# Work moved between engines (key shift and residual add on GpSimd, some images on full fp32 matmuls), with a new PSUM bank plan, a new instruction order and a pair-major x layout

A Trainium2 kernel in raw Bass, reviewed for correctness before it was run.

## The reference

~~~python
import numpy as np
import jax
import jax.numpy as jnp
def _softmax(x, axis=-1):
    return jax.nn.softmax(x, axis=axis)
def _gelu(x):
    return jax.nn.gelu(x, approximate=True)
def _silu(x):
    return jax.nn.silu(x)
def _sigmoid(x):
    return jax.nn.sigmoid(x)
def _layernorm(x, axis=-1, eps=1e-05):
    m = jnp.mean(x, axis=axis, keepdims=True)
    v = jnp.var(x, axis=axis, keepdims=True)
    return (x - m) / jnp.sqrt(v + eps)
def _scatter_add(tgt, idx, src, axis=0):
    return tgt.at[idx].add(src)
def _segment_sum(src, seg, n):
    return jax.ops.segment_sum(src, seg, n)
kernel_name = 'mk_conv_seq_d1_conv_nchw512_r4_563306'
def setup_inputs(seed: int=0):
    np.random.seed(seed)
    _w = jnp.asarray
    def _rec_inputs():
        import jax
        import jax.numpy as jnp
        _gk = jax.random.key(seed)
        x = -0.000125 + 0.9999 * jax.random.normal(jax.random.fold_in(_gk, 1), (16, 128, 16, 16), jnp.float32)
        return x
    x = _rec_inputs()
    def _L0_conv_setup():
        import jax, jax.numpy as jnp
        import numpy as np
        B, C, H, W, HEADS = (16, 128, 16, 16, 8)
        EPS = 1e-05
        key = jax.random.key(seed)
        ks = jax.random.split(key, 5)
        s = C ** (-0.5)
        return {'x': jax.random.normal(ks[0], (B, C, H, W), dtype=jnp.float32), 'Wq': jax.random.normal(ks[1], (C, C), dtype=jnp.float32) * s, 'Wk': jax.random.normal(ks[2], (C, C), dtype=jnp.float32) * s, 'Wv': jax.random.normal(ks[3], (C, C), dtype=jnp.float32) * s, 'Wo': jax.random.normal(ks[4], (C, C), dtype=jnp.float32) * s, 'gamma': jnp.ones((C,), dtype=jnp.float32), 'beta': jnp.zeros((C,), dtype=jnp.float32)}
    _L0_conv_all = _L0_conv_setup()
    _L0_conv_in = {k: v for k, v in _L0_conv_all.items() if k in ('Wq', 'Wk', 'Wv', 'Wo', 'gamma', 'beta')}
    del _L0_conv_all
    return {'x': x, 'L0_conv_Wq': _L0_conv_in['Wq'], 'L0_conv_Wk': _L0_conv_in['Wk'], 'L0_conv_Wv': _L0_conv_in['Wv'], 'L0_conv_Wo': _L0_conv_in['Wo'], 'L0_conv_gamma': _L0_conv_in['gamma'], 'L0_conv_beta': _L0_conv_in['beta']}
def reference(x, L0_conv_Wq, L0_conv_Wk, L0_conv_Wv, L0_conv_Wo, L0_conv_gamma, L0_conv_beta):
    import jax
    import jax.numpy as jnp
    def _L0_conv_ref(x, Wq, Wk, Wv, Wo, gamma, beta):
        import jax, jax.numpy as jnp
        import numpy as np
        B, C, H, W, HEADS = (16, 128, 16, 16, 8)
        EPS = 1e-05
        Bb, Cc, Hh, Ww = x.shape
        d = Cc // HEADS
        n = Hh * Ww
        def proj(Wt):
            return jnp.einsum('oc,bchw->bohw', Wt, x).reshape(Bb, HEADS, d, n)
        q = proj(Wq)
        k = proj(Wk)
        v = proj(Wv)
        k = jax.nn.softmax(k, axis=-2)
        context = jnp.einsum('bhdn,bhen->bhde', k, v)
        out = jnp.einsum('bhdn,bhde->bhen', q, context)
        out = out.reshape(Bb, Cc, Hh, Ww)
        out = jnp.einsum('oc,bchw->bohw', Wo, out)
        y = out + x
        mean = jnp.mean(y, axis=(0, 2, 3), keepdims=True)
        var = jnp.var(y, axis=(0, 2, 3), keepdims=True)
        yn = (y - mean) * jax.lax.rsqrt(var + EPS)
        return yn * gamma[None, :, None, None] + beta[None, :, None, None]
    def _gn(v, G=32, eps=1e-05):
        B_, C_, H_, W_ = v.shape
        g = v.reshape(B_, G, C_ // G, H_, W_)
        m = jnp.mean(g, axis=(2, 3, 4), keepdims=True)
        s = jnp.var(g, axis=(2, 3, 4), keepdims=True)
        return ((g - m) / jnp.sqrt(s + eps)).reshape(v.shape)
    def _ln_c(v, eps=1e-06):
        m = jnp.mean(v, axis=1, keepdims=True)
        s = jnp.var(v, axis=1, keepdims=True)
        return (v - m) / jnp.sqrt(s + eps)
    def _ln_t(v, eps=1e-05):
        m = jnp.mean(v, axis=-1, keepdims=True)
        s = jnp.var(v, axis=-1, keepdims=True)
        return (v - m) / jnp.sqrt(s + eps)
    def _to_tokens(v):
        B_, C_, H_, W_ = v.shape
        return v.reshape(B_, C_, H_ * W_).transpose(0, 2, 1)
    def _from_tokens(t, like):
        B_, C_, H_, W_ = like.shape
        return t.transpose(0, 2, 1).reshape(B_, C_, H_, W_)
    x = _L0_conv_ref(x, L0_conv_Wq, L0_conv_Wk, L0_conv_Wv, L0_conv_Wo, L0_conv_gamma, L0_conv_beta)
    return x
_drawn_inputs = setup_inputs
def setup_inputs(seed=0):
    import zlib
    import numpy as np
    out = dict(_drawn_inputs(seed))
    spreads = {'L0_conv_gamma': (1.0, 0.2), 'L0_conv_beta': (0.0, 0.1)}
    factors = {}
    for name, (base, spread) in spreads.items():
        noise = np.random.default_rng([zlib.crc32(name.encode()), seed]).standard_normal(out[name].shape)
        drawn = base * np.exp(spread * noise) if base else spread * noise
        out[name] = jnp.asarray(drawn.astype(out[name].dtype))
    for name, factor in factors.items():
        out[name] = (out[name] * factor).astype(out[name].dtype)
    return out
~~~

## The kernel before

This version passed the check below.

~~~python
from contextlib import ExitStack
import concourse.bass as bass
from concourse import mybir
ALU = mybir.AluOpType
ACT = mybir.ActivationFunctionType
AX = mybir.AxisListType
F32 = mybir.dt.float32
F32R = mybir.dt.float32r
BF16 = mybir.dt.bfloat16
B = 16
C = 128
N = 256
HEADS = 8
D = C // HEADS
CH = N // 128
T = 32
PAIRS = B // 2
PN = 2 * N
EPS = 1e-5
KV_BANK = [1, 0, 2, 3, 5, 6, 0, 1, 2, 3, 6, 7, 0, 1, 6, 7]
CT_BANK = {0: 4, 2: 1, 4: 4, 6: 3, 8: 2, 10: 0, 12: 5, 14: 4}
A_BANK = {0: 5, 2: 2, 4: 5, 6: 4, 8: 1, 10: 1, 12: 6, 14: 3}
Y_BANK = {0: 3, 2: 3, 4: 2, 6: 6, 8: 7, 10: 2, 12: 7, 14: 5}
SPLIT_BY_VECTOR = 0
COUNTS = 8
COPIED = 10
WHOLE = ()
WARM_UP = 7
STORES = [
    (0, 1, [("vector", 0, 1)]),
    (4, 6, [("vector", 4, 6)]),
    (1, 2, [("vector", 1, 2)]),
    (8, 12, [("vector", 8, 10), ("scalar", 10, 12)]),
    (2, 4, [("vector", 2, 4)]),
    (12, 16, [("vector", 12, 14), ("vector", 14, 16)]),
    (6, 8, [("scalar", 6, 8)]),
]
def attention_batchnorm(nc: bass.Bass, x, w, affine, out):
    with ExitStack() as ctx:
        def sb(name, shape, dt=F32):
            return ctx.enter_context(nc.sbuf_tensor(name, shape, dt))
        def ps(name, shape, dt=F32):
            return ctx.enter_context(nc.psum_tensor(name, shape, dt))
        def sem(name):
            return ctx.enter_context(nc.semaphore(name))
        w_sb = sb("w_sb", [C, 5 * C])
        wkv = w_sb[:, 0:2 * C]
        wq = w_sb[:, 2 * C:3 * C]
        woT = w_sb[:, 3 * C:4 * C]
        woT_turned = w_sb[:, 4 * C:5 * C]
        wkv_hi = sb("wkv_hi", [C, 2 * C], F32R)
        wkv_lo = sb("wkv_lo", [C, 2 * C], F32R)
        same_head = sb("same_head", [C, C])
        two_blocks = sb("two_blocks", [C, 2 * T])
        head_mask = sb("head_mask", [C, T])
        identity = sb("identity", [C, 2, C], BF16)
        gamma_beta = sb("gamma_beta", [C, 2])
        x_sb = sb("x_sb", [C, PAIRS, PN])
        y_sb = sb("y_sb", [C, PAIRS, PN])
        x_hi = sb("x_hi", [C, B, N], F32R)
        x_lo = sb("x_lo", [C, B, N], F32R)
        k_max = sb("k_max", [128, B, CH * HEADS])
        probs = sb("probs", [128, B * CH, C])
        k_sum = sb("k_sum", [128, B, CH * HEADS])
        k_inv = sb("k_inv", [128, B, CH * HEADS])
        v_sb = sb("v_sb", [128, B * CH, C])
        ct_sb = sb("ct_sb", [C, B, T])
        u_sb = sb("u_sb", [C, B, C])
        a_hi = sb("a_hi", [C, B, C], F32R)
        a_lo = sb("a_lo", [C, B, C], F32R)
        stats = sb("stats", [C, COUNTS * 6])
        mean_var = sb("mean_var", [C, 2])
        eps = sb("eps", [C, 1])
        std = sb("std", [C, 1])
        rstd = sb("rstd", [C, 1])
        mean_gamma = sb("mean_gamma", [C, 1])
        scale = sb("scale", [C, 1])
        shift = sb("shift", [C, 1])
        banks = ps("banks", [128, 8, 512])
        wkv_landed = sem("wkv_landed")
        wqo_landed = sem("wqo_landed")
        affine_landed = sem("affine_landed")
        x_landed = [sem(f"x_landed{i}") for i in range(8)]
        mask_step = sem("mask_step")
        consts_ready = sem("consts_ready")
        w_hi_ready = sem("w_hi_ready")
        w_lo_ready = sem("w_lo_ready")
        x_hi_ready = sem("x_hi_ready")
        x_lo_ready = sem("x_lo_ready")
        lo_by_vector = sem("lo_by_vector")
        kv_ready = sem("kv_ready")
        max_ready = sem("max_ready")
        shift_ready = sem("shift_ready")
        exp_ready = sem("exp_ready")
        sum_ready = sem("sum_ready")
        inv_ready = sem("inv_ready")
        probs_ready = sem("probs_ready")
        v_ready = sem("v_ready")
        ct_ready = sem("ct_ready")
        ct_masked = sem("ct_masked")
        u_ready = sem("u_ready")
        u_copied = sem("u_copied")
        a_ready = sem("a_ready")
        a_hi_ready = sem("a_hi_ready")
        a_lo_ready = sem("a_lo_ready")
        y_ready = sem("y_ready")
        y_copied = sem("y_copied")
        y_counted = sem("y_counted")
        aggregated = sem("aggregated")
        rstd_ready = sem("rstd_ready")
        mean_gamma_ready = sem("mean_gamma_ready")
        affine_ready = sem("affine_ready")
        std_ready = sem("std_ready")
        out_by_vector = sem("out_by_vector")
        out_by_scalar = sem("out_by_scalar")
        stored = sem("stored")
        PIECES = [(0, 1), (1, 2), (2, 4), (4, 6), (6, 8), (8, 10), (10, 12), (12, 16)]
        x_view = x_sb[:, :, :].rearrange("c p (b n) -> c (p b) n", n=N)
        y_view = y_sb[:, :, :].rearrange("c p (b n) -> c (p b) n", n=N)
        def piece_of(image):
            return next(i for i, (lo, hi) in enumerate(PIECES) if lo <= image < hi)
        def kv_ps(lo, hi):
            if hi - lo == 1:
                return banks[:, KV_BANK[lo], :].rearrange("n (g c) -> n g c", g=CH)
            return banks[:, KV_BANK[lo]:KV_BANK[lo + 1] + 1:KV_BANK[lo + 1] - KV_BANK[lo], :].rearrange(
                "n i (g c) -> n (i g) c", g=CH)
        def ct_ps(lo, hi):
            return banks[:, CT_BANK[lo], 0:(hi - lo) * T]
        def u_banks(lo, hi):
            return [CT_BANK[lo]] if hi - lo == 1 else sorted((CT_BANK[lo], A_BANK[lo]))
        def u_ps(lo, hi):
            used = u_banks(lo, hi)
            if hi - lo == 1:
                return banks[:, used[0]:used[0] + 1, 2 * T:2 * T + C]
            return banks[:, used[0]:used[1] + 1:used[1] - used[0], 2 * T:2 * T + C]
        def a_ps(lo, hi):
            return banks[:, A_BANK[lo], 0:(hi - lo) * C].rearrange("c (b o) -> c b o", o=C)
        def y_ps(lo, hi):
            first = lo if lo in Y_BANK else lo - 1
            return banks[:, Y_BANK[first], (lo - first) * N:(hi - first) * N].rearrange("c (b n) -> c b n", n=N)
        def y_source(lo, hi):
            return y_view[:, lo:hi, :] if hi <= COPIED else y_ps(lo, hi)
        def sync_program(sp):
            for i, (lo, hi) in enumerate(PIECES):
                sp.dma_start(x_view[:, lo:hi, :], x[:, lo:hi, :]).then_inc(x_landed[i], 16)
                if i == 4:
                    sp.dma_start(w_sb[:, 2 * C:5 * C], w[:, 2 * C:5 * C]).then_inc(wqo_landed, 16)
            sp.dma_start(gamma_beta[:, :], affine).then_inc(affine_landed, 16)
            vector_steps = scalar_steps = 0
            for lo, hi, made_by in STORES:
                for engine, _, _ in made_by:
                    if engine == "vector":
                        vector_steps += 1
                        sp.wait_ge(out_by_vector, vector_steps)
                    else:
                        scalar_steps += 1
                        sp.wait_ge(out_by_scalar, scalar_steps)
                sp.dma_start(out[:, lo:hi, :], y_view[:, lo:hi, :]).then_inc(stored, 16)
            sp.wait_ge(stored, 16 * len(STORES))
        def gpsimd_program(pool):
            nc.gpsimd.memset(same_head[:, :], 1.0).then_inc(mask_step, 1)
            nc.gpsimd.memset(identity[:, :, :], 0.0).then_inc(mask_step, 1)
            pool.wait_ge(mask_step, 2)
            blocks = same_head[:, :].rearrange("p (h d) -> p h d", d=D)
            nc.gpsimd.affine_select(out=blocks, in_=blocks, compare_op=ALU.is_ge, fill=0.0, base=0,
                                    pattern=[[-D, HEADS], [0, D]], channel_multiplier=1).then_inc(mask_step, 1)
            pool.wait_ge(mask_step, 3)
            nc.gpsimd.affine_select(out=blocks, in_=blocks, compare_op=ALU.is_ge, fill=0.0, base=D - 1,
                                    pattern=[[D, HEADS], [0, D]], channel_multiplier=-1).then_inc(mask_step, 1)
            pool.wait_ge(mask_step, 4)
            nc.gpsimd.tensor_tensor(two_blocks[:, :], same_head[:, 0:2 * T], same_head[:, 2 * T:4 * T],
                                    ALU.add).then_inc(mask_step, 1)
            pool.wait_ge(mask_step, 5)
            nc.gpsimd.tensor_tensor(head_mask[:, :], two_blocks[:, 0:T], two_blocks[:, T:2 * T],
                                    ALU.add).then_inc(consts_ready, 1)
            nc.gpsimd.affine_select(out=identity[:, :, :], in_=identity[:, :, :], compare_op=ALU.not_equal,
                                    fill=1.0, base=0, pattern=[[0, 2], [-1, C]],
                                    channel_multiplier=1).then_inc(consts_ready, 1)
            def split_lo(lo, hi):
                pool.wait_ge(x_hi_ready, hi)
                nc.gpsimd.tensor_tensor(x_lo[:, lo:hi, :], x_view[:, lo:hi, :], x_hi[:, lo:hi, :].bitcast(F32),
                                        ALU.subtract).then_inc(x_lo_ready, hi - lo)
            def normalise(lo, hi):
                pool.wait_ge(inv_ready, hi)
                inv = k_inv[:, lo:hi, :].rearrange("n i (g o) -> n (i g) o", o=1)
                heads = probs[:, CH * lo:CH * hi].rearrange("n g (h d) -> n (g h) d", d=D)
                nc.gpsimd.tensor_tensor(heads, heads, inv.to_broadcast([128, (hi - lo) * CH * HEADS, D]),
                                        ALU.mult).then_inc(probs_ready, hi - lo)
            split_lo(0, 1)
            split_lo(1, 2)
            split_lo(2, 3)
            split_lo(3, 4)
            split_lo(4, 6)
            normalise(0, 1)
            split_lo(6, 7)
            split_lo(7, 8)
            normalise(1, 2)
            split_lo(8, 9)
            split_lo(9, 10)
            split_lo(10, 12)
            split_lo(12, 13)
            normalise(2, 4)
            normalise(4, 6)
            split_lo(13, 14)
            split_lo(14, 16)
            normalise(6, 8)
            normalise(8, 10)
            normalise(10, 12)
            normalise(12, 14)
            normalise(14, 16)
        def scalar_program(act):
            act.dma_start(w_sb[:, 0:2 * C], w[:, 0:2 * C]).then_inc(wkv_landed, 16)
            def split_hi(lo, hi):
                act.wait_ge(x_landed[piece_of(hi - 1)], 16)
                nc.scalar.activation(x_hi[:, lo:hi, :], x_view[:, lo:hi, :], ACT.Copy).then_inc(x_hi_ready, hi - lo)
            def exponentials(lo, hi):
                act.wait_ge(shift_ready, hi)
                chunks = probs[:, CH * lo:CH * hi]
                nc.scalar.activation(chunks, chunks, ACT.Exp).then_inc(exp_ready, hi - lo)
            def copy_values(lo, hi):
                act.wait_ge(shift_ready, hi)
                nc.scalar.activation(v_sb[:, CH * lo:CH * hi], kv_ps(lo, hi)[:, :, C:2 * C],
                                     ACT.Copy).then_inc(v_ready, hi - lo)
            def copy_u(lo, hi):
                act.wait_ge(u_ready, hi)
                nc.scalar.activation(u_sb[:, lo:hi, :], u_ps(lo, hi), ACT.Copy).then_inc(u_copied, hi - lo)
            def split_a_hi(lo, hi):
                act.wait_ge(a_ready, hi)
                nc.scalar.activation(a_hi[:, lo:hi, :], a_ps(lo, hi), ACT.Copy).then_inc(a_hi_ready, hi - lo)
            def copy_y(lo, hi):
                act.wait_ge(y_ready, hi)
                nc.scalar.activation(y_view[:, lo:hi, :], y_ps(lo, hi), ACT.Copy).then_inc(y_copied, hi - lo)
            split_hi(0, 1)
            split_hi(1, 2)
            split_hi(2, 3)
            split_hi(3, 4)
            split_hi(4, 6)
            exponentials(0, 1)
            copy_values(0, 1)
            copy_values(1, 2)
            exponentials(1, 2)
            split_hi(6, 7)
            split_hi(7, 8)
            split_hi(8, 9)
            copy_values(2, 4)
            exponentials(2, 4)
            split_hi(9, 10)
            copy_values(4, 6)
            split_hi(10, 12)
            exponentials(4, 6)
            split_hi(12, 13)
            split_hi(13, 14)
            copy_values(6, 8)
            exponentials(6, 8)
            split_hi(14, 16)
            copy_values(8, 10)
            exponentials(8, 10)
            copy_u(0, 2)
            copy_values(10, 12)
            copy_u(2, 4)
            exponentials(10, 12)
            split_a_hi(0, 2)
            copy_y(0, 2)
            split_a_hi(2, 4)
            copy_u(4, 6)
            copy_values(12, 14)
            exponentials(12, 14)
            copy_u(6, 8)
            copy_u(8, 10)
            exponentials(14, 16)
            split_a_hi(4, 6)
            copy_values(14, 16)
            split_a_hi(6, 8)
            split_a_hi(8, 10)
            copy_y(2, 4)
            copy_y(4, 6)
            copy_y(6, 8)
            copy_y(8, 10)
            copy_u(10, 12)
            copy_u(12, 14)
            copy_u(14, 16)
            split_a_hi(10, 12)
            split_a_hi(12, 14)
            split_a_hi(14, 16)
            act.wait_ge(aggregated, 1)
            nc.scalar.activation(std[:, :], mean_var[:, 1:2], ACT.Sqrt, bias=eps[:, 0:1]).then_inc(std_ready, 1)
            act.wait_ge(affine_ready, 2)
            for engine, lo, hi in (step for _, _, made_by in STORES for step in made_by):
                if engine == "scalar":
                    nc.scalar.activation(y_view[:, lo:hi, :], y_source(lo, hi), ACT.Identity,
                                         bias=shift[:, 0:1], scale=scale[:, 0:1]).then_inc(out_by_scalar, 1)
        def vector_program(dve):
            nc.vector.memset(eps[:, :], EPS)
            dve.wait_ge(wkv_landed, 16)
            nc.vector.tensor_copy(wkv_hi[:, :], wkv).then_inc(w_hi_ready, 1)
            dve.wait_ge(w_hi_ready, 1)
            nc.vector.tensor_tensor(wkv_lo[:, :], wkv, wkv_hi[:, :].bitcast(F32), ALU.subtract).then_inc(w_lo_ready, 1)
            def split_lo(lo, hi):
                dve.wait_ge(x_hi_ready, hi)
                nc.vector.tensor_tensor(x_lo[:, lo:hi, :], x_view[:, lo:hi, :], x_hi[:, lo:hi, :].bitcast(F32),
                                        ALU.subtract).then_inc(lo_by_vector, hi - lo)
            def keys(lo, hi):
                return kv_ps(lo, hi)[:, :, 0:C].rearrange("n g (h d) -> n g h d", d=D)
            def largest_keys(lo, hi):
                dve.wait_ge(kv_ready, hi)
                nc.vector.tensor_reduce(k_max[:, lo:hi, :], keys(lo, hi), AX.X, ALU.max).then_inc(max_ready, hi - lo)
            def shift_keys(lo, hi):
                dve.wait_ge(max_ready, hi)
                largest = k_max[:, lo:hi, :].rearrange("n i (g h o) -> n (i g) h o", g=CH, o=1)
                nc.vector.tensor_tensor(probs[:, CH * lo:CH * hi].rearrange("n g (h d) -> n g h d", d=D),
                                        keys(lo, hi), largest.to_broadcast([128, (hi - lo) * CH, HEADS, D]),
                                        ALU.subtract).then_inc(shift_ready, hi - lo)
            def sum_heads(lo, hi):
                dve.wait_ge(exp_ready, hi)
                nc.vector.tensor_reduce(k_sum[:, lo:hi, :],
                                        probs[:, CH * lo:CH * hi].rearrange("n g (h d) -> n (g h) d", d=D),
                                        AX.X, ALU.add).then_inc(sum_ready, hi - lo)
            def invert_sums(lo, hi):
                dve.wait_ge(sum_ready, hi)
                nc.vector.reciprocal(k_inv[:, lo:hi, :], k_sum[:, lo:hi, :]).then_inc(inv_ready, hi - lo)
            def mask_context(lo, hi):
                dve.wait_ge(ct_ready, hi)
                if lo == 0:
                    dve.wait_ge(consts_ready, 2)
                mask = head_mask[:, :].rearrange("e (o d) -> e o d", o=1).to_broadcast([C, hi - lo, T])
                nc.vector.tensor_tensor(ct_sb[:, lo:hi], ct_ps(lo, hi).rearrange("e (b d) -> e b d", d=T),
                                        mask, ALU.mult).then_inc(ct_masked, hi - lo)
            def split_a_lo(lo, hi):
                dve.wait_ge(a_hi_ready, hi)
                nc.vector.tensor_tensor(a_lo[:, lo:hi, :], a_ps(lo, hi), a_hi[:, lo:hi, :].bitcast(F32),
                                        ALU.subtract).then_inc(a_lo_ready, hi - lo)
            def count_y(lo, hi, slot):
                if hi <= COPIED:
                    dve.wait_ge(y_copied, hi)
                else:
                    dve.wait_ge(y_ready, hi)
                nc.vector.bn_stats(stats[:, slot * 6:(slot + 1) * 6],
                                   y_source(lo, hi).rearrange("c b n -> c (b n)")).then_inc(y_counted, 1)
            largest_keys(0, 1)
            shift_keys(0, 1)
            largest_keys(1, 2)
            shift_keys(1, 2)
            sum_heads(0, 1)
            invert_sums(0, 1)
            largest_keys(2, 4)
            sum_heads(1, 2)
            shift_keys(2, 4)
            invert_sums(1, 2)
            largest_keys(4, 6)
            shift_keys(4, 6)
            sum_heads(2, 4)
            largest_keys(6, 8)
            invert_sums(2, 4)
            mask_context(0, 2)
            shift_keys(6, 8)
            sum_heads(4, 6)
            largest_keys(8, 10)
            invert_sums(4, 6)
            shift_keys(8, 10)
            largest_keys(10, 12)
            mask_context(2, 4)
            shift_keys(10, 12)
            sum_heads(6, 8)
            sum_heads(8, 10)
            mask_context(4, 6)
            invert_sums(6, 8)
            invert_sums(8, 10)
            split_a_lo(0, 2)
            sum_heads(10, 12)
            largest_keys(12, 14)
            invert_sums(10, 12)
            count_y(0, 2, 0)
            shift_keys(12, 14)
            split_a_lo(2, 4)
            mask_context(6, 8)
            largest_keys(14, 16)
            mask_context(8, 10)
            shift_keys(14, 16)
            sum_heads(12, 14)
            mask_context(10, 12)
            invert_sums(12, 14)
            sum_heads(14, 16)
            split_a_lo(4, 6)
            invert_sums(14, 16)
            split_a_lo(6, 8)
            split_a_lo(8, 10)
            count_y(2, 4, 1)
            count_y(4, 6, 2)
            count_y(6, 8, 3)
            mask_context(12, 14)
            mask_context(14, 16)
            count_y(8, 10, 4)
            split_a_lo(10, 12)
            split_a_lo(12, 14)
            split_a_lo(14, 16)
            count_y(10, 12, 5)
            count_y(12, 14, 6)
            count_y(14, 16, 7)
            dve.wait_ge(y_counted, COUNTS)
            nc.vector.bn_aggr(mean_var[:, :], stats[:, :]).then_inc(aggregated, 1)
            dve.wait_ge(aggregated, 1)
            dve.wait_ge(affine_landed, 16)
            nc.vector.tensor_tensor(mean_gamma[:, :], mean_var[:, 0:1], gamma_beta[:, 0:1],
                                    ALU.mult).then_inc(mean_gamma_ready, 1)
            dve.wait_ge(std_ready, 1)
            nc.vector.reciprocal(rstd[:, :], std[:, :]).then_inc(rstd_ready, 1)
            dve.wait_ge(rstd_ready, 1)
            nc.vector.tensor_tensor(scale[:, :], rstd[:, :], gamma_beta[:, 0:1], ALU.mult).then_inc(affine_ready, 1)
            dve.wait_ge(mean_gamma_ready, 1)
            nc.vector.scalar_tensor_tensor(out=shift[:, :], in0=mean_gamma[:, :], scalar=rstd[:, 0:1],
                                           in1=gamma_beta[:, 1:2], op0=ALU.mult, op1=ALU.subtract,
                                           reverse1=True).then_inc(affine_ready, 1)
            dve.wait_ge(affine_ready, 2)
            for engine, lo, hi in (step for _, _, made_by in STORES for step in made_by):
                if engine == "vector":
                    nc.vector.tensor_scalar(y_view[:, lo:hi, :], y_source(lo, hi), scale[:, 0:1], shift[:, 0:1],
                                            ALU.mult, ALU.add).then_inc(out_by_vector, 1)
        def tensor_program(pe):
            def wait_for_low(images):
                if images <= SPLIT_BY_VECTOR:
                    pe.wait_ge(lo_by_vector, images)
                else:
                    pe.wait_ge(x_lo_ready, images - SPLIT_BY_VECTOR)
            def project(image):
                if image in WHOLE:
                    pe.wait_ge(wkv_landed, 16)
                    pe.wait_ge(x_landed[piece_of(image)], 16)
                    for g in range(CH):
                        last = nc.tensor.matmul(kv_ps(image, image + 1)[:, g, :], x_view[:, image, g * 128:(g + 1) * 128],
                                                wkv, start=g == 0, stop=True, skip_group_check=True)
                    last.then_inc(kv_ready, 1)
                    return
                pe.wait_ge(w_hi_ready, 1)
                pe.wait_ge(x_hi_ready, image + 1)
                def pass_over(xs, ws, start, stop):
                    for g in range(CH):
                        last = nc.tensor.matmul(kv_ps(image, image + 1)[:, g, :], xs[:, image, g * 128:(g + 1) * 128],
                                                ws[:, :], start=start and g == 0, stop=stop, skip_group_check=True)
                    return last
                pass_over(x_hi, wkv_hi, True, False)
                pe.wait_ge(w_lo_ready, 1)
                pass_over(x_hi, wkv_lo, False, False)
                wait_for_low(image + 1)
                pass_over(x_lo, wkv_hi, False, True).then_inc(kv_ready, 1)
            def context(lo, hi):
                pe.wait_ge(probs_ready, hi)
                pe.wait_ge(v_ready, hi)
                for image in range(lo, hi):
                    ct = ct_ps(lo, hi)[:, (image - lo) * T:(image - lo + 1) * T]
                    for g in range(CH):
                        for t in range(0, C, T):
                            to = (t + (image - lo) * T) % C
                            last = nc.tensor.matmul(ct[to:to + T, :], v_sb[:, image * CH + g, t:t + T],
                                                    probs[:, image * CH + g, t:t + T], start=(g == 0),
                                                    stop=(g == CH - 1), tile_position=(0, to), skip_group_check=True)
                last.then_inc(ct_ready, hi - lo)
            def times_wo(lo, hi):
                if lo == 0:
                    pe.wait_ge(wqo_landed, 16)
                pe.wait_ge(ct_masked, hi)
                for image in range(lo, hi):
                    u = u_ps(lo, hi)[:, image - lo, :]
                    wo = woT_turned if image > lo else woT
                    for t in range(0, C, T):
                        to = (t - (image - lo) * T) % C
                        last = nc.tensor.matmul(u[to:to + T, :], ct_sb[t:t + T, image, :], wo[t:t + T, :],
                                                start=True, stop=True, tile_position=(t, to), skip_group_check=True)
                last.then_inc(u_ready, hi - lo)
            def times_wq(lo, hi):
                if lo == 0:
                    pe.wait_ge(consts_ready, 2)
                pe.wait_ge(u_copied, hi)
                a = a_ps(lo, hi).rearrange("c b o -> c (b o)")
                nc.tensor.matmul(a, identity[:, 0, :], identity[:, 0:hi - lo, :].rearrange("c b o -> c (b o)"),
                                 start=True, stop=False)
                nc.tensor.matmul(a, wq, u_sb[:, lo:hi, :].rearrange("c b o -> c (b o)"), start=False, stop=True
                                 ).then_inc(a_ready, hi - lo)
            def apply(lo, hi):
                pe.wait_ge(a_hi_ready, hi)
                def pass_over(a, xs, start, stop):
                    for image in range(lo, hi):
                        last = nc.tensor.matmul(y_ps(image, image + 1)[:, 0, :], a[:, image, :], xs[:, image, :],
                                                start=start and image == lo, stop=stop, skip_group_check=True)
                    return last
                if any(image in WHOLE for image in range(lo, hi)):
                    pe.wait_ge(x_hi_ready, hi)
                    wait_for_low(hi)
                pass_over(a_hi, x_hi, True, False)
                pass_over(a_hi, x_lo, False, False)
                pe.wait_ge(a_lo_ready, hi)
                pass_over(a_lo, x_hi, False, True).then_inc(y_ready, hi - lo)
            zeros = nc.const_aps.tensor(0.0, [128, 128], F32)
            for _ in range(WARM_UP):
                nc.tensor.matmul(banks[:, 7, 0:128], zeros, zeros, start=True, stop=True)
            project(0)
            project(1)
            project(2)
            project(3)
            project(4)
            project(5)
            pe.wait_ge(v_ready, 2)
            project(6)
            project(7)
            context(0, 2)
            pe.wait_ge(v_ready, 4)
            project(8)
            project(9)
            pe.wait_ge(v_ready, 6)
            project(10)
            project(11)
            pe.wait_ge(v_ready, 8)
            project(12)
            context(2, 4)
            times_wo(0, 2)
            pe.wait_ge(v_ready, 10)
            times_wo(2, 4)
            pe.wait_ge(u_copied, 2)
            context(4, 6)
            times_wq(0, 2)
            pe.wait_ge(u_copied, 4)
            project(13)
            pe.wait_ge(v_ready, 12)
            project(14)
            apply(0, 2)
            project(15)
            times_wq(2, 4)
            times_wo(4, 6)
            pe.wait_ge(y_copied, 2)
            context(6, 8)
            pe.wait_ge(a_lo_ready, 4)
            context(8, 10)
            pe.wait_ge(v_ready, 14)
            context(10, 12)
            pe.wait_ge(u_copied, 6)
            times_wo(6, 8)
            times_wo(8, 10)
            times_wq(4, 6)
            times_wq(6, 8)
            times_wq(8, 10)
            apply(2, 4)
            apply(4, 6)
            pe.wait_ge(v_ready, 16)
            apply(6, 8)
            apply(8, 10)
            context(12, 14)
            context(14, 16)
            times_wo(10, 12)
            pe.wait_ge(y_copied, 8)
            times_wo(12, 14)
            times_wo(14, 16)
            times_wq(10, 12)
            times_wq(12, 14)
            times_wq(14, 16)
            apply(10, 12)
            pe.wait_ge(y_copied, 10)
            apply(12, 14)
            apply(14, 16)
        sync_program(nc.sync)
        gpsimd_program(nc.gpsimd)
        scalar_program(nc.scalar)
        vector_program(nc.vector)
        tensor_program(nc.tensor)
def kernel(x, L0_conv_Wq, L0_conv_Wk, L0_conv_Wv, L0_conv_Wo, L0_conv_gamma, L0_conv_beta):
    import numpy as np
    import concourse.bacc as bacc
    from concourse.bass_utils import run_bass_kernel_spmd
    x = np.asarray(x)
    shape = x.shape
    arrays = {
        "x_dram": np.ascontiguousarray(x.reshape(B, C, N).transpose(1, 0, 2)),
        "w_dram": np.concatenate([np.asarray(L0_conv_Wk).T, np.asarray(L0_conv_Wv).T,
                                  np.asarray(L0_conv_Wq), np.asarray(L0_conv_Wo).T,
                                  np.roll(np.asarray(L0_conv_Wo).T, T, axis=0)], axis=1),
        "affine_dram": np.stack([np.asarray(L0_conv_gamma), np.asarray(L0_conv_beta)], axis=1),
    }
    nc = bacc.Bacc("TRN2", target_bir_lowering=False, num_devices=1)
    args = [nc.dram_tensor(n, a.shape, mybir.dt.from_np(a.dtype), kind="ExternalInput").ap()
            for n, a in arrays.items()]
    args.append(nc.dram_tensor("out_dram", (C, B, N), F32, kind="ExternalOutput").ap())
    attention_batchnorm(nc, *args)
    result = run_bass_kernel_spmd(nc, [arrays], core_ids=[0])
    return result.results[0]["out_dram"].transpose(1, 0, 2).reshape(shape)
~~~

## The change

The change rebalances the five engines of the fused attention and batch-norm kernel. Images 0, 2 and 3 are projected with one fp32 matmul pass instead of three split passes, and pair 1 is also applied in fp32, so images 2 and 3 need no high/low split. GpSimd subtracts the key maximum for pairs 5 and 6 from an SBUF copy, and adds x for pairs 1, 3 and 4 in place of the identity matmul. The PSUM banks are reassigned, every compute engine's program is reordered to match, and x is stored pair-major in DRAM.

~~~diff
--- before.py
+++ after.py
@@ -16,17 +16,21 @@
 T = 32
 PAIRS = B // 2
 PN = 2 * N
 EPS = 1e-5
-KV_BANK = [1, 0, 2, 3, 5, 6, 0, 1, 2, 3, 6, 7, 0, 1, 6, 7]
-CT_BANK = {0: 4, 2: 1, 4: 4, 6: 3, 8: 2, 10: 0, 12: 5, 14: 4}
-A_BANK = {0: 5, 2: 2, 4: 5, 6: 4, 8: 1, 10: 1, 12: 6, 14: 3}
-Y_BANK = {0: 3, 2: 3, 4: 2, 6: 6, 8: 7, 10: 2, 12: 7, 14: 5}
-SPLIT_BY_VECTOR = 0
+KV_BANK = [0, 1, 2, 3, 4, 5, 0, 1, 2, 3, 4, 5, 0, 1, 2, 3]
+CT_BANK = {0: 6, 2: 6, 4: 4, 6: 7, 8: 1, 10: 5, 12: 7, 14: 0}
+A_BANK = {0: 7, 2: 5, 4: 3, 6: 6, 8: 2, 10: 4, 12: 6, 14: 1}
+Y_BANK = {0: 5, 2: 0, 4: 4, 6: 1, 8: 6, 10: 5, 12: 2, 14: 7}
+SPLIT_BY_VECTOR = 2
 COUNTS = 8
 COPIED = 10
-WHOLE = ()
+WHOLE = (0, 2, 3)
 WARM_UP = 7
+UNSPLIT = (2, 3)
+APPLIED_WHOLE = (1,)
+X_BY_GPSIMD = (1, 3, 4)
+SHIFTED_BY_GPSIMD = (5, 6)
 STORES = [
     (0, 1, [("vector", 0, 1)]),
     (4, 6, [("vector", 4, 6)]),
     (1, 2, [("vector", 1, 2)]),
@@ -59,15 +63,17 @@
         y_sb = sb("y_sb", [C, PAIRS, PN])
         x_hi = sb("x_hi", [C, B, N], F32R)
         x_lo = sb("x_lo", [C, B, N], F32R)
         k_max = sb("k_max", [128, B, CH * HEADS])
+        k_sb = sb("k_sb", [128, B * CH, C])
         probs = sb("probs", [128, B * CH, C])
         k_sum = sb("k_sum", [128, B, CH * HEADS])
         k_inv = sb("k_inv", [128, B, CH * HEADS])
         v_sb = sb("v_sb", [128, B * CH, C])
         ct_sb = sb("ct_sb", [C, B, T])
         u_sb = sb("u_sb", [C, B, C])
         a_hi = sb("a_hi", [C, B, C], F32R)
+        a_sb = sb("a_sb", [C, B, C])
         a_lo = sb("a_lo", [C, B, C], F32R)
         stats = sb("stats", [C, COUNTS * 6])
         mean_var = sb("mean_var", [C, 2])
         eps = sb("eps", [C, 1])
@@ -90,8 +96,10 @@
         lo_by_vector = sem("lo_by_vector")
         kv_ready = sem("kv_ready")
         max_ready = sem("max_ready")
         shift_ready = sem("shift_ready")
+        keys_copied = sem("keys_copied")
+        shifted_by_pool = sem("shifted_by_pool")
         exp_ready = sem("exp_ready")
         sum_ready = sem("sum_ready")
         inv_ready = sem("inv_ready")
         probs_ready = sem("probs_ready")
@@ -104,8 +112,9 @@
         a_hi_ready = sem("a_hi_ready")
         a_lo_ready = sem("a_lo_ready")
         y_ready = sem("y_ready")
         y_copied = sem("y_copied")
+        x_added = sem("x_added")
         y_counted = sem("y_counted")
         aggregated = sem("aggregated")
         rstd_ready = sem("rstd_ready")
         mean_gamma_ready = sem("mean_gamma_ready")
@@ -116,10 +125,22 @@
         stored = sem("stored")
         PIECES = [(0, 1), (1, 2), (2, 4), (4, 6), (6, 8), (8, 10), (10, 12), (12, 16)]
         x_view = x_sb[:, :, :].rearrange("c p (b n) -> c (p b) n", n=N)
         y_view = y_sb[:, :, :].rearrange("c p (b n) -> c (p b) n", n=N)
+        def in_memory(lo, hi):
+            if hi - lo == 1:
+                return x[lo // 2, :, lo % 2 * N:(lo % 2 + 1) * N]
+            return x[lo // 2:hi // 2].rearrange("p c n -> c p n")
+        def in_sbuf(lo, hi):
+            if hi - lo == 1:
+                return x_sb[:, lo // 2, lo % 2 * N:(lo % 2 + 1) * N]
+            return x_sb[:, lo // 2:hi // 2, :]
         def piece_of(image):
             return next(i for i, (lo, hi) in enumerate(PIECES) if lo <= image < hi)
+        def by_gpsimd(images):
+            return sum(i // 2 in SHIFTED_BY_GPSIMD for i in range(images))
+        def split(images):
+            return sum(i not in UNSPLIT for i in range(images))
         def kv_ps(lo, hi):
             if hi - lo == 1:
                 return banks[:, KV_BANK[lo], :].rearrange("n (g c) -> n g c", g=CH)
             return banks[:, KV_BANK[lo]:KV_BANK[lo + 1] + 1:KV_BANK[lo + 1] - KV_BANK[lo], :].rearrange(
@@ -134,16 +155,18 @@
                 return banks[:, used[0]:used[0] + 1, 2 * T:2 * T + C]
             return banks[:, used[0]:used[1] + 1:used[1] - used[0], 2 * T:2 * T + C]
         def a_ps(lo, hi):
             return banks[:, A_BANK[lo], 0:(hi - lo) * C].rearrange("c (b o) -> c b o", o=C)
+        def split_images(images):
+            return sum(i // 2 not in APPLIED_WHOLE for i in range(images))
         def y_ps(lo, hi):
             first = lo if lo in Y_BANK else lo - 1
             return banks[:, Y_BANK[first], (lo - first) * N:(hi - first) * N].rearrange("c (b n) -> c b n", n=N)
         def y_source(lo, hi):
             return y_view[:, lo:hi, :] if hi <= COPIED else y_ps(lo, hi)
         def sync_program(sp):
             for i, (lo, hi) in enumerate(PIECES):
-                sp.dma_start(x_view[:, lo:hi, :], x[:, lo:hi, :]).then_inc(x_landed[i], 16)
+                sp.dma_start(in_sbuf(lo, hi), in_memory(lo, hi)).then_inc(x_landed[i], 16)
                 if i == 4:
                     sp.dma_start(w_sb[:, 2 * C:5 * C], w[:, 2 * C:5 * C]).then_inc(wqo_landed, 16)
             sp.dma_start(gamma_beta[:, :], affine).then_inc(affine_landed, 16)
             vector_steps = scalar_steps = 0
@@ -176,104 +199,121 @@
             nc.gpsimd.affine_select(out=identity[:, :, :], in_=identity[:, :, :], compare_op=ALU.not_equal,
                                     fill=1.0, base=0, pattern=[[0, 2], [-1, C]],
                                     channel_multiplier=1).then_inc(consts_ready, 1)
             def split_lo(lo, hi):
-                pool.wait_ge(x_hi_ready, hi)
+                pool.wait_ge(x_hi_ready, split(hi))
                 nc.gpsimd.tensor_tensor(x_lo[:, lo:hi, :], x_view[:, lo:hi, :], x_hi[:, lo:hi, :].bitcast(F32),
                                         ALU.subtract).then_inc(x_lo_ready, hi - lo)
+            def shift_keys(lo, hi):
+                pool.wait_ge(max_ready, hi)
+                pool.wait_ge(keys_copied, by_gpsimd(hi))
+                largest = k_max[:, lo:hi, :].rearrange("n i (g o) -> n (i g) o", o=1)
+                nc.gpsimd.tensor_tensor(probs[:, CH * lo:CH * hi].rearrange("n g (h d) -> n (g h) d", d=D),
+                                        k_sb[:, CH * lo:CH * hi].rearrange("n g (h d) -> n (g h) d", d=D),
+                                        largest.to_broadcast([128, (hi - lo) * CH * HEADS, D]),
+                                        ALU.subtract).then_inc(shifted_by_pool, hi - lo)
+            def add_x(lo, hi):
+                pool.wait_ge(y_copied, hi)
+                nc.gpsimd.tensor_tensor(y_view[:, lo:hi, :], y_view[:, lo:hi, :], x_view[:, lo:hi, :],
+                                        ALU.add).then_inc(x_added, hi - lo)
             def normalise(lo, hi):
                 pool.wait_ge(inv_ready, hi)
                 inv = k_inv[:, lo:hi, :].rearrange("n i (g o) -> n (i g) o", o=1)
                 heads = probs[:, CH * lo:CH * hi].rearrange("n g (h d) -> n (g h) d", d=D)
                 nc.gpsimd.tensor_tensor(heads, heads, inv.to_broadcast([128, (hi - lo) * CH * HEADS, D]),
                                         ALU.mult).then_inc(probs_ready, hi - lo)
-            split_lo(0, 1)
-            split_lo(1, 2)
-            split_lo(2, 3)
-            split_lo(3, 4)
-            split_lo(4, 6)
-            normalise(0, 1)
-            split_lo(6, 7)
-            split_lo(7, 8)
-            normalise(1, 2)
+            split_lo(4, 5)
+            split_lo(5, 6)
+            split_lo(6, 8)
+            normalise(0, 2)
             split_lo(8, 9)
             split_lo(9, 10)
             split_lo(10, 12)
-            split_lo(12, 13)
+            split_lo(12, 14)
+            split_lo(14, 16)
             normalise(2, 4)
             normalise(4, 6)
-            split_lo(13, 14)
-            split_lo(14, 16)
             normalise(6, 8)
             normalise(8, 10)
+            shift_keys(10, 12)
+            shift_keys(12, 14)
             normalise(10, 12)
             normalise(12, 14)
+            add_x(2, 4)
             normalise(14, 16)
+            add_x(6, 8)
+            add_x(8, 10)
         def scalar_program(act):
             act.dma_start(w_sb[:, 0:2 * C], w[:, 0:2 * C]).then_inc(wkv_landed, 16)
             def split_hi(lo, hi):
                 act.wait_ge(x_landed[piece_of(hi - 1)], 16)
                 nc.scalar.activation(x_hi[:, lo:hi, :], x_view[:, lo:hi, :], ACT.Copy).then_inc(x_hi_ready, hi - lo)
+            def copy_keys(lo, hi):
+                act.wait_ge(max_ready, hi)
+                chunks = slice(CH * lo, CH * hi)
+                nc.scalar.activation(k_sb[:, chunks], kv_ps(lo, hi)[:, :, 0:C], ACT.Copy).then_inc(keys_copied, hi - lo)
             def exponentials(lo, hi):
-                act.wait_ge(shift_ready, hi)
+                if lo // 2 in SHIFTED_BY_GPSIMD:
+                    act.wait_ge(shifted_by_pool, by_gpsimd(hi))
+                else:
+                    act.wait_ge(shift_ready, hi - by_gpsimd(hi))
                 chunks = probs[:, CH * lo:CH * hi]
                 nc.scalar.activation(chunks, chunks, ACT.Exp).then_inc(exp_ready, hi - lo)
             def copy_values(lo, hi):
-                act.wait_ge(shift_ready, hi)
+                if lo // 2 in SHIFTED_BY_GPSIMD:
+                    act.wait_ge(max_ready, hi)
+                else:
+                    act.wait_ge(shift_ready, hi - by_gpsimd(hi))
                 nc.scalar.activation(v_sb[:, CH * lo:CH * hi], kv_ps(lo, hi)[:, :, C:2 * C],
                                      ACT.Copy).then_inc(v_ready, hi - lo)
             def copy_u(lo, hi):
                 act.wait_ge(u_ready, hi)
                 nc.scalar.activation(u_sb[:, lo:hi, :], u_ps(lo, hi), ACT.Copy).then_inc(u_copied, hi - lo)
             def split_a_hi(lo, hi):
                 act.wait_ge(a_ready, hi)
-                nc.scalar.activation(a_hi[:, lo:hi, :], a_ps(lo, hi), ACT.Copy).then_inc(a_hi_ready, hi - lo)
+                nc.scalar.activation((a_sb if lo // 2 in APPLIED_WHOLE else a_hi)[:, lo:hi, :], a_ps(lo, hi), ACT.Copy).then_inc(a_hi_ready, hi - lo)
             def copy_y(lo, hi):
                 act.wait_ge(y_ready, hi)
                 nc.scalar.activation(y_view[:, lo:hi, :], y_ps(lo, hi), ACT.Copy).then_inc(y_copied, hi - lo)
             split_hi(0, 1)
             split_hi(1, 2)
-            split_hi(2, 3)
-            split_hi(3, 4)
-            split_hi(4, 6)
-            exponentials(0, 1)
-            copy_values(0, 1)
-            copy_values(1, 2)
-            exponentials(1, 2)
-            split_hi(6, 7)
-            split_hi(7, 8)
-            split_hi(8, 9)
+            split_hi(4, 5)
+            split_hi(5, 6)
+            split_hi(6, 8)
+            exponentials(0, 2)
+            copy_values(0, 2)
+            split_hi(8, 10)
+            split_hi(10, 12)
+            exponentials(2, 4)
             copy_values(2, 4)
-            exponentials(2, 4)
-            split_hi(9, 10)
+            split_hi(12, 14)
+            split_hi(14, 16)
+            exponentials(4, 6)
             copy_values(4, 6)
-            split_hi(10, 12)
-            exponentials(4, 6)
-            split_hi(12, 13)
-            split_hi(13, 14)
+            exponentials(6, 8)
             copy_values(6, 8)
-            exponentials(6, 8)
-            split_hi(14, 16)
+            copy_u(0, 2)
+            split_a_hi(0, 2)
+            exponentials(8, 10)
             copy_values(8, 10)
-            exponentials(8, 10)
-            copy_u(0, 2)
+            copy_keys(10, 12)
             copy_values(10, 12)
+            copy_keys(12, 14)
+            copy_values(12, 14)
+            copy_y(0, 2)
+            copy_values(14, 16)
             copy_u(2, 4)
             exponentials(10, 12)
-            split_a_hi(0, 2)
-            copy_y(0, 2)
+            copy_u(4, 6)
+            copy_u(6, 8)
+            exponentials(12, 14)
             split_a_hi(2, 4)
-            copy_u(4, 6)
-            copy_values(12, 14)
-            exponentials(12, 14)
-            copy_u(6, 8)
+            exponentials(14, 16)
             copy_u(8, 10)
-            exponentials(14, 16)
             split_a_hi(4, 6)
-            copy_values(14, 16)
             split_a_hi(6, 8)
+            copy_y(2, 4)
             split_a_hi(8, 10)
-            copy_y(2, 4)
             copy_y(4, 6)
             copy_y(6, 8)
             copy_y(8, 10)
             copy_u(10, 12)
@@ -295,9 +335,9 @@
             nc.vector.tensor_copy(wkv_hi[:, :], wkv).then_inc(w_hi_ready, 1)
             dve.wait_ge(w_hi_ready, 1)
             nc.vector.tensor_tensor(wkv_lo[:, :], wkv, wkv_hi[:, :].bitcast(F32), ALU.subtract).then_inc(w_lo_ready, 1)
             def split_lo(lo, hi):
-                dve.wait_ge(x_hi_ready, hi)
+                dve.wait_ge(x_hi_ready, split(hi))
                 nc.vector.tensor_tensor(x_lo[:, lo:hi, :], x_view[:, lo:hi, :], x_hi[:, lo:hi, :].bitcast(F32),
                                         ALU.subtract).then_inc(lo_by_vector, hi - lo)
             def keys(lo, hi):
                 return kv_ps(lo, hi)[:, :, 0:C].rearrange("n g (h d) -> n g h d", d=D)
@@ -329,67 +369,64 @@
                 dve.wait_ge(a_hi_ready, hi)
                 nc.vector.tensor_tensor(a_lo[:, lo:hi, :], a_ps(lo, hi), a_hi[:, lo:hi, :].bitcast(F32),
                                         ALU.subtract).then_inc(a_lo_ready, hi - lo)
             def count_y(lo, hi, slot):
-                if hi <= COPIED:
+                if lo // 2 in X_BY_GPSIMD:
+                    dve.wait_ge(x_added, sum(i // 2 in X_BY_GPSIMD for i in range(hi)))
+                elif hi <= COPIED:
                     dve.wait_ge(y_copied, hi)
                 else:
                     dve.wait_ge(y_ready, hi)
                 nc.vector.bn_stats(stats[:, slot * 6:(slot + 1) * 6],
                                    y_source(lo, hi).rearrange("c b n -> c (b n)")).then_inc(y_counted, 1)
-            largest_keys(0, 1)
-            shift_keys(0, 1)
-            largest_keys(1, 2)
-            shift_keys(1, 2)
-            sum_heads(0, 1)
-            invert_sums(0, 1)
+            split_lo(0, 1)
+            split_lo(1, 2)
+            largest_keys(0, 2)
+            shift_keys(0, 2)
             largest_keys(2, 4)
-            sum_heads(1, 2)
+            sum_heads(0, 2)
             shift_keys(2, 4)
-            invert_sums(1, 2)
+            invert_sums(0, 2)
             largest_keys(4, 6)
+            sum_heads(2, 4)
             shift_keys(4, 6)
-            sum_heads(2, 4)
             largest_keys(6, 8)
-            invert_sums(2, 4)
             mask_context(0, 2)
             shift_keys(6, 8)
             sum_heads(4, 6)
             largest_keys(8, 10)
+            sum_heads(6, 8)
+            shift_keys(8, 10)
+            invert_sums(2, 4)
             invert_sums(4, 6)
-            shift_keys(8, 10)
+            invert_sums(6, 8)
             largest_keys(10, 12)
-            mask_context(2, 4)
-            shift_keys(10, 12)
-            sum_heads(6, 8)
             sum_heads(8, 10)
-            mask_context(4, 6)
-            invert_sums(6, 8)
+            largest_keys(12, 14)
             invert_sums(8, 10)
             split_a_lo(0, 2)
+            largest_keys(14, 16)
+            shift_keys(14, 16)
+            mask_context(2, 4)
+            mask_context(4, 6)
+            count_y(0, 2, 0)
+            mask_context(6, 8)
+            mask_context(8, 10)
             sum_heads(10, 12)
-            largest_keys(12, 14)
             invert_sums(10, 12)
-            count_y(0, 2, 0)
-            shift_keys(12, 14)
-            split_a_lo(2, 4)
-            mask_context(6, 8)
-            largest_keys(14, 16)
-            mask_context(8, 10)
-            shift_keys(14, 16)
             sum_heads(12, 14)
-            mask_context(10, 12)
             invert_sums(12, 14)
             sum_heads(14, 16)
             split_a_lo(4, 6)
+            split_a_lo(6, 8)
             invert_sums(14, 16)
-            split_a_lo(6, 8)
             split_a_lo(8, 10)
             count_y(2, 4, 1)
             count_y(4, 6, 2)
-            count_y(6, 8, 3)
+            mask_context(10, 12)
             mask_context(12, 14)
             mask_context(14, 16)
+            count_y(6, 8, 3)
             count_y(8, 10, 4)
             split_a_lo(10, 12)
             split_a_lo(12, 14)
             split_a_lo(14, 16)
@@ -430,18 +467,18 @@
                                                 wkv, start=g == 0, stop=True, skip_group_check=True)
                     last.then_inc(kv_ready, 1)
                     return
                 pe.wait_ge(w_hi_ready, 1)
-                pe.wait_ge(x_hi_ready, image + 1)
+                pe.wait_ge(x_hi_ready, split(image + 1))
                 def pass_over(xs, ws, start, stop):
                     for g in range(CH):
                         last = nc.tensor.matmul(kv_ps(image, image + 1)[:, g, :], xs[:, image, g * 128:(g + 1) * 128],
                                                 ws[:, :], start=start and g == 0, stop=stop, skip_group_check=True)
                     return last
                 pass_over(x_hi, wkv_hi, True, False)
                 pe.wait_ge(w_lo_ready, 1)
                 pass_over(x_hi, wkv_lo, False, False)
-                wait_for_low(image + 1)
+                wait_for_low(split(image + 1))
                 pass_over(x_lo, wkv_hi, False, True).then_inc(kv_ready, 1)
             def context(lo, hi):
                 pe.wait_ge(probs_ready, hi)
                 pe.wait_ge(v_ready, hi)
@@ -470,25 +507,33 @@
                 if lo == 0:
                     pe.wait_ge(consts_ready, 2)
                 pe.wait_ge(u_copied, hi)
                 a = a_ps(lo, hi).rearrange("c b o -> c (b o)")
-                nc.tensor.matmul(a, identity[:, 0, :], identity[:, 0:hi - lo, :].rearrange("c b o -> c (b o)"),
-                                 start=True, stop=False)
-                nc.tensor.matmul(a, wq, u_sb[:, lo:hi, :].rearrange("c b o -> c (b o)"), start=False, stop=True
+                plain = lo // 2 in X_BY_GPSIMD
+                if not plain:
+                    nc.tensor.matmul(a, identity[:, 0, :], identity[:, 0:hi - lo, :].rearrange("c b o -> c (b o)"),
+                                     start=True, stop=False)
+                nc.tensor.matmul(a, wq, u_sb[:, lo:hi, :].rearrange("c b o -> c (b o)"), start=plain, stop=True
                                  ).then_inc(a_ready, hi - lo)
             def apply(lo, hi):
                 pe.wait_ge(a_hi_ready, hi)
+                if lo // 2 in APPLIED_WHOLE:
+                    for image in range(lo, hi):
+                        last = nc.tensor.matmul(y_ps(image, image + 1)[:, 0, :], a_sb[:, image, :], x_view[:, image, :],
+                                                start=image == lo, stop=True, skip_group_check=True)
+                    last.then_inc(y_ready, hi - lo)
+                    return
                 def pass_over(a, xs, start, stop):
                     for image in range(lo, hi):
                         last = nc.tensor.matmul(y_ps(image, image + 1)[:, 0, :], a[:, image, :], xs[:, image, :],
                                                 start=start and image == lo, stop=stop, skip_group_check=True)
                     return last
                 if any(image in WHOLE for image in range(lo, hi)):
-                    pe.wait_ge(x_hi_ready, hi)
-                    wait_for_low(hi)
+                    pe.wait_ge(x_hi_ready, split(hi))
+                    wait_for_low(split(hi))
                 pass_over(a_hi, x_hi, True, False)
                 pass_over(a_hi, x_lo, False, False)
-                pe.wait_ge(a_lo_ready, hi)
+                pe.wait_ge(a_lo_ready, split_images(hi))
                 pass_over(a_lo, x_hi, False, True).then_inc(y_ready, hi - lo)
             zeros = nc.const_aps.tensor(0.0, [128, 128], F32)
             for _ in range(WARM_UP):
                 nc.tensor.matmul(banks[:, 7, 0:128], zeros, zeros, start=True, stop=True)
@@ -504,56 +549,54 @@
             context(0, 2)
             pe.wait_ge(v_ready, 4)
             project(8)
             project(9)
+            times_wo(0, 2)
             pe.wait_ge(v_ready, 6)
             project(10)
+            times_wq(0, 2)
             project(11)
             pe.wait_ge(v_ready, 8)
             project(12)
+            project(13)
+            pe.wait_ge(v_ready, 10)
+            project(14)
+            project(15)
+            pe.wait_ge(v_ready, 12)
+            apply(0, 2)
             context(2, 4)
-            times_wo(0, 2)
-            pe.wait_ge(v_ready, 10)
+            context(4, 6)
+            context(6, 8)
+            pe.wait_ge(y_copied, 2)
             times_wo(2, 4)
-            pe.wait_ge(u_copied, 2)
-            context(4, 6)
-            times_wq(0, 2)
+            pe.wait_ge(v_ready, 14)
+            context(8, 10)
+            pe.wait_ge(v_ready, 16)
+            times_wo(4, 6)
             pe.wait_ge(u_copied, 4)
-            project(13)
-            pe.wait_ge(v_ready, 12)
-            project(14)
-            apply(0, 2)
-            project(15)
-            times_wq(2, 4)
-            times_wo(4, 6)
-            pe.wait_ge(y_copied, 2)
-            context(6, 8)
-            pe.wait_ge(a_lo_ready, 4)
-            context(8, 10)
-            pe.wait_ge(v_ready, 14)
-            context(10, 12)
-            pe.wait_ge(u_copied, 6)
             times_wo(6, 8)
             times_wo(8, 10)
+            times_wq(2, 4)
             times_wq(4, 6)
             times_wq(6, 8)
+            apply(2, 4)
             times_wq(8, 10)
-            apply(2, 4)
             apply(4, 6)
-            pe.wait_ge(v_ready, 16)
             apply(6, 8)
             apply(8, 10)
+            context(10, 12)
             context(12, 14)
+            pe.wait_ge(y_copied, 4)
             context(14, 16)
+            pe.wait_ge(y_copied, 6)
             times_wo(10, 12)
-            pe.wait_ge(y_copied, 8)
+            pe.wait_ge(y_copied, 10)
             times_wo(12, 14)
             times_wo(14, 16)
             times_wq(10, 12)
             times_wq(12, 14)
             times_wq(14, 16)
             apply(10, 12)
-            pe.wait_ge(y_copied, 10)
             apply(12, 14)
             apply(14, 16)
         sync_program(nc.sync)
         gpsimd_program(nc.gpsimd)
@@ -566,9 +609,10 @@
     from concourse.bass_utils import run_bass_kernel_spmd
     x = np.asarray(x)
     shape = x.shape
     arrays = {
-        "x_dram": np.ascontiguousarray(x.reshape(B, C, N).transpose(1, 0, 2)),
+        "x_dram": np.ascontiguousarray(
+            x.reshape(PAIRS, 2, C, N).transpose(0, 2, 1, 3).reshape(PAIRS, C, PN)),
         "w_dram": np.concatenate([np.asarray(L0_conv_Wk).T, np.asarray(L0_conv_Wv).T,
                                   np.asarray(L0_conv_Wq), np.asarray(L0_conv_Wo).T,
                                   np.roll(np.asarray(L0_conv_Wo).T, T, axis=0)], axis=1),
         "affine_dram": np.stack([np.asarray(L0_conv_gamma), np.asarray(L0_conv_beta)], axis=1),
~~~

## The check

The check is the build for the chip, then a run in the instruction-level simulator with its race detector on. The run must end, and the outputs must be finite and agree with the reference within bounds. The ways it can end:

A. it passes
B. a data race: two accesses to the same memory (SBUF, PSUM or DRAM) that nothing orders, a PSUM bank conflict among them
C. a semaphore race: a wait that different increments can meet, or an increment or clear that is not ordered with a wait and can change what the wait sees
D. deadlock or hang: instructions wait on each other for ever, whether the build finds the cycle, the simulator stops, or the run times out
E. NaN or inf turns up in an output or on the way
F. wrong values: finite, but they differ from the reference by more than the check allows
G. a read of memory that was never written or still holds another tile's data, or an access out of bounds
H. the build refuses the kernel: no space, an operand or instruction that the hardware rules do not allow, or a check of the builder such as low-precision accumulation
I. the chip stops the program with an error

## The review, before the run

**PSUM banks, the largest risk.** `KV_BANK`, `CT_BANK`, `A_BANK` and `Y_BANK` all change. Each bank in PE order, with the wait that frees it:
- Bank 0: projections 0, 6, 12 (`v_ready` 2, 8); y of pair 1 (`v_ready` 14); ct of pair 7 (`y_copied` 4); u of pair 7 (`ct_masked` 16).
- Bank 1: projections 1, 7, 13; ct and u of pair 4 (`v_ready` 14, `ct_masked` 10); y of pair 3 (`u_copied` 10, taken in `times_wq(8, 10)`); u and a of pair 7 (`y_copied` 10, `u_copied` 16).
- Bank 2: projections 2, 8, 14; u and a of pair 4 (`v_ready` 16, `u_copied` 10); y of pair 6 (`a_lo_ready` 8, already taken in `apply(8, 10)`).
- Bank 3: projections 3, 9, 15; u and a of pair 2 (`v_ready` 16, `u_copied` 6).
- Bank 4: projections 4, 10; ct and u of pair 2 (`v_ready` 12, `ct_masked` 6); y of pair 2 (`u_copied` 6); u and a of pair 5 (`y_copied` 6, `u_copied` 12).
- Bank 5: projections 5, 11; y of pair 0 (`v_ready` 12); u and a of pair 1 (`y_copied` 2, `u_copied` 4); ct and u of pair 5 (`a_hi_ready` 4, `ct_masked` 12); y of pair 5 (`u_copied` 12).
- Bank 6: ct and u of pair 0; ct of pair 1 (`u_copied` 2); u of pairs 1 and 3 (`ct_masked` 4, `u_copied` 4); a of pair 3 (`u_copied` 8); y of pair 4 (`a_lo_ready` 6); u and a of pair 6 (`y_copied` 10, `u_copied` 14).
- Bank 7: warm-up; u and a of pair 0; ct of pair 3 (`a_lo_ready` 2); u of pair 3 (`ct_masked` 8); ct and u of pair 6 (`u_copied` 8, `ct_masked` 14); y of pair 7 (`u_copied` 14).

VectorE and ScalarE are also ordered on each bank. The Trainium skill's PSUM page counts even read against read as a collision. For pairs 5 and 6, `copy_keys` and `copy_values` both wait on `max_ready`, and VectorE does not read those banks again. Pair 7 waits for 16 − 4 = 12 on `shift_ready`, and VectorE supplies 5·2 + 2 = 12.

**Least trust.** Banks 4 and 5 are reused on `v_ready` 12 alone, although `copy_keys(10, 12)` also reads them. It stands before `copy_values(10, 12)` on the in-order ScalarE. The passing version leans on the same rule: `nc.vector.memset(eps[:, :], EPS)` has no semaphore and is covered by a later VectorE increment.

**Semaphore counts.**
- `x_hi_ready` rises 1, 2, 3, 4, 6, …, 14, matching `split(5)` = 3, `split(8)` = 6 and `split(16)` = 14.
- `wait_for_low`: image 1 needs `lo_by_vector` 2. Image 4 needs `x_lo_ready` 1. Image 15 needs 12, and GpSimd makes 12.
- `a_lo_ready`: `split_images` gives 2, 4, 6, 8, 10, 12, 14; `split_a_lo` skips only pair 1.
- `x_added`: waits 2, 4, 6 match the three `add_x` calls. `keys_copied` and `shifted_by_pool`: 2, then 4.
- Each progress semaphore has one incrementing engine, with pairs in ascending order.

**Deadlock.** A trace of all five programs finishes. The tight spots:
- `mask_context(0, 2)` before `shift_keys(6, 8)` needs `normalise(0, 2)`, `copy_values(0, 2)` and `project(7)`, none of which needs `shift_keys(6, 8)`.
- `sum_heads(14, 16)` needs `split_a_hi(2, 4)`, hence `times_wo(8, 10)`, hence `mask_context(8, 10)`, which is earlier on VectorE.
- `add_x(2, 4)` precedes `normalise(14, 16)`, but `copy_y(2, 4)` needs no later probabilities.

**Unwritten memory.** `x_hi` and `x_lo` of images 2 and 3 and `a_hi`/`a_lo` of pair 1 are never written or read; `apply(2, 4)` uses `a_sb` and `x_view`. `k_sb` is read only for images 10–13, which are copied. All eight `stats` slots are filled.

**Accumulation flags.** The fp32 paths start on the first matmul of the bank only. The second finds clear bits in disjoint columns and overwrites, as the skill's PSUM page describes. With `plain`, the only matmul starts the group.

**Layout and numerics.** The host reshape gives `x_dram[p, c, b*256+n]`, matching `x_sb`. All KV and u pairs use adjacent banks, so the `(i g)` merge is uniform. Pairs 1, 3 and 4 lose the identity exactly where `add_x` runs. Image 0 is whole in projection, but its split is awaited in `apply`.

**SBUF and output.** The total is about 159 KiB per partition. ScalarE's final read of images 6–7 follows `add_x` through `x_added`, `aggregated` and `affine_ready`.

A 0.89, B 0.04, C 0.01, D 0.01, E 0.01, F 0.02, G 0.01, H 0.01, I 0.00
Forecast: A

## The result

The version passed the check. It also gave the right result on a Trainium2 chip.

## Which parts matter

Each of these was run through the same check:

- the change without its part at lines 389 to 480 (from `count_y(6, 8, 3)`) of the kernel before: deadlocked ("DeadlockException: Deadlock detected! / simulate(): machine quiescent with 17 timeline(s) still parked — deadlock: /   core 0 I-121: parked on SemWait { wait: SyncWait { sync_type: semaphore, id: 125, ant_name: Some("inv_ready"), wait_mode: sem_ge_imm, wait_value: Some(12), wait_reg: None }, receive_overhead_ns: 8 }")
- the change without its part at lines 486 to 570 (from `pe.wait_ge(x_hi_ready, hi)`) of the kernel before: was refused by the build ("AssertionError: in_.size() = 4096, out.size() = 32768 in_.shape = (16, 256), out.shape = (128, 256) /   line 625, in kernel: attention_batchnorm(nc, *args) /   line 603, in attention_batchnorm: sync_program(nc.sync)")

## Why

The version passed the check and also gave the right result on a Trainium2 chip. Two runs with a part left out bear on two places. The rest is argued from the code.

**Counts after images 2 and 3 lose their split.** ScalarE now adds 14 to `x_hi_ready`: four calls of 1 and five of 2. GpSimd adds 12 to `x_lo_ready`, and VectorE adds 2 to `lo_by_vector`. `pe.wait_ge(x_hi_ready, split(image + 1))` asks for 14 at image 15, and `wait_for_low(split(image + 1))` asks for 14 − 2 = 12, so both are met.

The first run put back `image + 1`, along with the old tail of the VectorE order and the old `times_wq` and `apply` branches. It deadlocked, and the printed waiter fits these counts:
- On TensorE, `project(14)` would wait for 15 where 14 is all there is. It stands before `project(15)`, so `kv_ready` stops at 14.
- On VectorE, `largest_keys(14, 16)` waits for `kv_ready` 16. It stands before `invert_sums(10, 12)`, so `inv_ready` stops at 10.
- On GpSimd, `normalise(10, 12)` then waits for `inv_ready` 12, which is the printed wait.

The same left-out part also removes the only `mask_context(10, 12)`. That call stands after `invert_sums(10, 12)` on VectorE, so it does not explain the wait on 12. The message does not print TensorE's wait.

**Host layout and load views.** `in_memory` indexes `x[lo // 2, :, lo % 2 * N:(lo % 2 + 1) * N]`, which needs `x_dram` as pairs × channels × 512. With the old host array of shape (128, 16, 256), the first load has a (16, 256) source against a (128, 256) destination. The second run was refused with exactly those shapes. It stopped at the first `dma_start`, so it says nothing about the TensorE order or the `apply` waits that were also put back.

**Bank reuse behind one wait.** Banks 4 and 5 hold images 10 and 11 until `pe.wait_ge(v_ready, 12)`. Three instructions read them. `largest_keys(10, 12)` raises `max_ready`, on which `copy_keys(10, 12)` waits, and `copy_values(10, 12)` follows on ScalarE and raises `v_ready`. One wait therefore covers all three, given that ScalarE finishes `copy_keys` before `copy_values`. With `copy_values` before `copy_keys`, the wait would no longer cover the key copy, and `apply(0, 2)` in bank 5 or `context(4, 6)` in bank 4 could overwrite keys still being read (not run).

**Shift counts split over two engines.** VectorE shifts pairs 0 to 4 and 7, 12 images in all. `act.wait_ge(shift_ready, hi - by_gpsimd(hi))` asks for 16 − 4 = 12 at the last pair. A plain `hi` there would wait for 16 for ever (not run).

**The residual.** `plain = lo // 2 in X_BY_GPSIMD` drops the identity matmul for pairs 1, 3 and 4, and `add_x` runs for exactly those pairs. `count_y` waits on `x_added` at 2, 4 and 6. Waiting on `y_copied` instead would leave the statistics unordered with the in-place add (not run).

**Pair 1 in fp32.** `split_a_hi(2, 4)` writes `a_sb`, and `apply(2, 4)` reads `a_sb` and `x_view`. The unwritten `x_hi`, `x_lo`, `a_hi` and `a_lo` slices are never touched. `split_images` keeps the `a_lo_ready` waits at 2, 4, 6, 8, 10, 12 and 14, the values VectorE produces.

Neither run isolates the new bank tables or the VectorE and ScalarE orders. How close the values came to the bounds is not shown.

## On a chip

The Trainium skill's PSUM page says that `has_written` bits persist from earlier kernels, and that colliding reads near the edge of the overlap window can return wrong data even without the error, so a simulator pass alone leaves real timing open. The code answers with waits for each bank and a `start` flag on the first matmul of each group, except that in `project` and `apply` the second column group of a bank has no flag and relies on the bits that the first matmul there cleared. The chip run was right. How many times it ran on the chip is not shown.

## The review in hindsight

The forecast of A was right. The deciding step was tracing each bank in TensorE order with the wait that frees it, together with the counts "matching `split(5)` = 3, `split(8)` = 6 and `split(16)` = 14". The first left-out run bears on those counts: the parked wait on `inv_ready` 12 is where GpSimd ends up when `project(14)` asks for 15.

The layout line, "The host reshape gives `x_dram[p, c, b*256+n]`, matching `x_sb`", is the agreement whose absence made the second run's build fail.

One real flaw is the SBUF figure. The listed tensors add up to about 158,800 bytes per partition, which is roughly 155 KiB, not "about 159 KiB". Thousands of bytes were read as KiB. The conclusion stands either way, since both are well below the space the skill gives.

The place named as least trusted, the reuse of banks 4 and 5 on `v_ready` 12, held up, although no left-out run tests it by itself.

## What to carry to other kernels

When some items skip a step that raises a semaphore, recount every wait on it: here waits on the image number, put back together with other parts, ended in a deadlock reported on a different semaphore. Follow the printed wait back through each engine's program order to the count that cannot be reached. When a DRAM layout changes, check the host array and the kernel's indexing of it together: here the build refused a load whose two sides differ in size, but a size test does not catch a wrong order of equal size.
